# A change to a kernel

A Trainium2 kernel in raw Bass. Each change is traced through the code before it is run; then its result is given, and at the end why.

## The inputs

From the reference program:

~~~python
kernel_name = 'mk_adaln_attn_ffn_d1_seqx_r4_608ff7'
~~~

The reference program's inputs, by name, type and shape:

~~~text
x: float32 [64, 64, 512]
itok_B_0_7: int32 [64]
itok_B_0_6: int32 [64]
L0_cond_weights: float32 [8, 64, 64]
L0_attn_Wq: float32 [512, 2048]
L0_attn_Wk: float32 [512, 2048]
L0_attn_Wv: float32 [512, 2048]
L0_attn_Wb: float32 [512, 16]
L0_attn_bb: float32 [16]
L0_attn_Wg: float32 [512, 2048]
L0_attn_Wo: float32 [2048, 512]
L0_attn_qconv_w: float32 [2048, 4]
L0_attn_qconv_b: float32 [2048]
L0_attn_kconv_w: float32 [2048, 4]
L0_attn_kconv_b: float32 [2048]
L0_attn_qn_w: float32 [128]
L0_attn_qn_b: float32 [128]
L0_attn_kn_w: float32 [128]
L0_attn_kn_b: float32 [128]
L0_cond2_W: float32 [512, 512]
L0_cond2_A: float32 [8, 16, 512]
L0_cond2_Bm: float32 [8, 512, 16]
L0_cond2_scalings: float32 [8]
L0_ffn_weight: float32 [512, 512]
L0_ffn_bias: float32 [512]
~~~

## The kernel

This version passes the check below. Parts that the changes do not touch are left out, as marked.

~~~python
from contextlib import ExitStack
import concourse.bass as bass
from concourse import mybir
F32 = mybir.dt.float32
F32R = mybir.dt.float32r
BF16 = mybir.dt.bfloat16
I32 = mybir.dt.int32
ALU = mybir.AluOpType
ACT = mybir.ActivationFunctionType
AX = mybir.AxisListType
P = 128
LN_EPS = 1e-5
# ... lines 13 to 15 left out
SLOT_TILES = {
# ... lines 17 to 31 left out
    12: ([("v", 0, 2, 2), ("v", 0, 2, 3)], []),
    13: ([("o", 0, 1, 0)], [("o", 0, 1, 1)]),
    14: ([("o", 0, 1, 2), ("o", 0, 1, 3)], [("v", 0, 3, 0)]),
# ... lines 35 to 40 stand in the diff
    2: ([], [("sw", 0, None, 0)]),
    3: ([], [("sw", 0, None, 1), ("gam", 0, None, 0)]),
    4: ([("sw", 0, None, 2), ("gr", 0, None, 0)], [("sw", 0, None, 3)]),
# ... lines 44 to 51 stand in the diff
         ("xqt", -1, None, 0), ("h", -1, None, 3), ("f", -1, None, 0), ("xqt", -1, None, 1), ("small", -1, None, 1),
         ("f", -1, None, 1), ("quant", -1, None, 2), ("quant", -1, None, 3), ("xqt", -1, None, 2), ("f", -1, None, 2),
         ("xqt", -1, None, 3), ("f", -1, None, 3)]),
}
# ... lines 56 to 63 stand in the diff
OG_RING, GT_RING, Y_RING, TILE_RING = 7, 5, 5, 4
def adaln_attn_ffn(nc, x, subjects, adapters, cond_w, Wq, Wk, Wv, Wb, bb, Wg, Wo, qconv_w, qconv_b,
                   kconv_w, kconv_b, qn_w, qn_b, kn_w, kn_b, W2, A2, B2, scalings, ffn_w, ffn_b, out):
    B, L, D = x.shape
    H = Wb.shape[1]
    DK = Wq.shape[1] // H
    KC = D // P
    TOK = B * L
    GROUP = 512
    GROUPS = TOK // GROUP
    HT = GROUP // P
    ROWS = GROUP // L
    SET = 4
    SETS = H // SET
    UNITS = GROUPS * H
    HALF = GROUP // 2
    HROWS = ROWS // 2
    NAD, RANK = A2.shape[0], A2.shape[1]
    PAIRS = HT // 2
    SMALL = 10
    SLOTS = UNITS + 5
    ROWS_SP = H + 4
    assert DK == P and D == 512 and NAD * RANK == P and H == 16 and L == 64 and HT == 4 and D == SET * P
# ... lines 87 to 89 left out
    wv_parts = Wv.rearrange("(k p) (s c) -> s k p c", p=P, s=SETS)
    wo_rows = Wo.rearrange("(h p) d -> h p d", p=P)
    keep_rows = nc.dram_tensor("keep_rows", [H, TOK], F32).ap()
    parts = {n: nc.dram_tensor(f"parts_{n}", [H, P, 2, 512], F32).ap() for n in "qkgvo"}
    parts_w2 = nc.dram_tensor("parts_w2", [KC, P, 2, 512], F32).ap()
# ... lines 95 to 97 left out
    with ExitStack() as ctx:
        def sb(name, shape, dt=F32):
# ... lines 100 to 105 left out
        w_big = {n: sb(f"w{n}", [P, 2, KC, D], F32R) for n in "ov"}
# ... lines 107 to 110 left out
        y = {n: sb(f"y_{n}", [P, Y_RING, GROUP]) for n in "qk"}
        sq = {n: sb(f"sq_{n}", [P, 2, GROUP]) for n in "qk"}
# ... lines 113 to 130 left out
        ident = sb("ident", [P, P])
# ... lines 132 to 134 left out
        conv = sb("conv", [P, 2, H, 5])
        ln = {"q": sb("ln_q", [P, 3]), "k": sb("ln_k", [P, 3])}
        bb_col = sb("bb_col", [H, 1])
        ad_scale = sb("ad_scale", [P, B])
        subj_row = sb("subj_row", [1, B], I32)
        cond_pair = sb("cond_pair", [P, HT, P])
# ... lines 141 to 144 left out
        stat = bank("stat")
# ... lines 146 to 152 left out
        conv_rows, small_rows = gt[0:H, 0:2, :], gt[0:H, 2, :]
        gamma_cols = xam[0:KC, 0:P]
        TAB_LOADS, LATE_LOADS = 4 + 4 + 1, 1 + 1 + 2
        SETUP_DVE, LATE_GAMMA, LATE_TERN = 15, 9, 23
        names = """tab_in turned c_first0 c_first1 c_first2 c_first3 late_in dense_in subj_in wb_in gamma_out w2_out setup_pool setup_dve setup_act late_dve
            x_in cond_in raw_in0 raw_in1 raw_in2 raw_in3 raw_in4 keep_out keep_in0 keep_in1 rows_in out_done
            saved_q saved_k saved_g saved_v saved_o wq_in wk_in wg_in wv_in wo_in
# ... lines 160 to 166 left out
        S = {n: sem(n) for n in names}
        def tiles_at(U, at):
            g, h = divmod(U, H)
# ... lines 170 to 177 stand in the diff
        for U in range(SLOTS):
            ring_order += [t for at in range(2) for t in tiles_at(U, at) if t[0] not in NO_BANK]
            if 0 <= U - 4 < UNITS:
                ring_order.append(("pv", U - 4, 0))
        ring_no = {t: n for n, t in enumerate(ring_order)}
        def ring_bank(kind, n, t):
            return ring[ring_no[kind, n, t] % TILE_RING]
        def made(kind, n, t=0):
            no = ring_no[kind, n, t]
            return S[f"ring_mm{no % TILE_RING}"], no // TILE_RING + 1
        def taken(kind, n, t=0):
            no = ring_no[kind, n, t]
            return S[f"ring_free{no % TILE_RING}"], no // TILE_RING + 1
        def made_sem(kind, n, t=0):
            return made(kind, n, t)[0]
        def taken_sem(kind, n, t=0):
            return taken(kind, n, t)[0]
        def split_blocks(U):
# ... lines 196 to 198 left out
            return own[:2] + SPLIT_PARTS.get(U, []) + own[2:]
        split_order = [b for U in range(-1, H + 3) for b in split_blocks(U)]
        split_no = {b: n for n, b in enumerate(split_order)}
        def block_tile(name, n):
            if name in "qkg":
                return w_both[name][:, 0], w_both[name][:, 1]
            return w_big[name][:, 0, n % 4, :], w_big[name][:, 1, n % 4, :]
        def block_both(name, n):
            if name in "qkg":
                return w_both[name][:].rearrange("p t k c -> p t (k c)").bitcast(F32)
            return w_big[name][:, :, n % 4, :].bitcast(F32)
        def block_src(name, n):
            if name in "qkg":
                return w_heads[name][n]
            return wv_parts[n // 4, n % 4] if name == "v" else wo_rows[n]
        def raw_slot(name, no):
# ... lines 215 to 221 stand in the diff
            return ap.rearrange("p (i b t) -> p b i t", b=2, t=L)[:, b]
        ctx.enter_context(nc.allow_non_contiguous_dma(reason="small columns, loaded once"))
        block = ctx.enter_context(nc.Block())
        @block.sync
        def _(sp):
            def save(name, n):
                sp.dma_start(parts[name][n], block_both(name, n)).then_inc(S[f"saved_{name}"], 16)
# ... lines 229 to 243 left out
            def load_x(g):
                if g == 1:
                    sp.wait_ge(*made("sw", 0, KC - 1))
# ... lines 247 to 249 left out
            def load_cond(g):
                sp.wait_ge(*made("cond", g - 1, HT - 1))
                for b in range(ROWS):
                    subj = sp.value_load(subj_row[0:1, bass.ds(g * ROWS + b, 1)], min_val=0, max_val=cond_w.shape[0] - 1)
                    at = L * (b % 2)
                    sp.dma_start(cond_pair[at:at + L, b // 2, at:at + L], cond_w[subj]).then_inc(S["cond_in"], 16)
            def load_head(name, u):
# ... lines 257 to 259 left out
                sp.dma_start(block_both(name, u % H), parts[name][u % H]).then_inc(S[f"w{name}_in"], 16)
            def load_keep(u):
# ... lines 262 to 266 left out
                rows = keep_rows[h:h + 1, g * GROUP:(g + 1) * GROUP].rearrange("o (i b t) -> o b i t", b=2, t=L)
                for b in range(2):
                    sp.dma_start(keep[b * L:(b + 1) * L, u % 2, :].rearrange("p (i t) -> p i t", t=L),
                                 rows[:, b].broadcast_to([L, HT, L])).then_inc(S[f"keep_in{u % 2}"], 16)
            def send_means(m):
                sp.wait_ge(S["mean_kept"], m + 1)
                for j in range(4 if m else 0):
                    sp.wait_ge(S[f"m_in_{'qk'[j % 2]}{j // 2}"], 16 * m)
                sp.dma_start(m_rows, rstd[0:P:32, :]).then_inc(S["m_out"], 16)
                sp.wait_ge(S["m_out"], 16 * (m + 1))
                for j in range(4):
                    x_ = "qk"[j % 2]
# ... lines 279 to 282 left out
            def send_rstd(m):
                sp.wait_ge(S["rr"], m + 1)
                for j in range(4 if m else 0):
                    sp.wait_ge(S[f"r_in_{'qk'[j % 2]}{j // 2}"], 16 * m)
                sp.dma_start(r_rows, rstd[0:P:32, :]).then_inc(S["r_out"], 16)
                sp.wait_ge(S["r_out"], 16 * (m + 1))
                for j in range(4):
                    x_ = "qk"[j % 2]
                    sp.dma_start(sq[x_][:, j // 2, :], r_rows[j:j + 1, :].broadcast_to([P, GROUP])
                                 ).then_inc(S[f"r_in_{x_}{j // 2}"], 16)
            def load_v(s, part):
                if part == 0:
                    sp.wait_ge(*made("v", s - 1, HT - 1))
                    if s == SETS:
                        sp.wait_ge(S["saved_v"], 16 * H)
                n = (s % SETS) * SET + part
                sp.dma_start(block_both("v", n), parts["v"][n]).then_inc(S["wv_in"], 16)
            def load_o(s, part):
                if part == 0:
                    if s % SETS:
                        sp.wait_ge(*made("o", s - 1, HT - 1))
                    else:
# ... lines 305 to 314 stand in the diff
                    if g == 0:
                        sp.wait_ge(S["saved_o"], 16 * H)
                        sp.wait_ge(S["w2_out"], 64)
                sp.dma_start(block_both("o", part), parts_w2[part]).then_inc(S["wo_in"], 16)
            sp.dma_start(subj_row[:], subjects.rearrange("(o b) -> o b", o=1)).then_inc(S["subj_in"], 16)
            load_x(0)
            load_raws(2)
            sp.wait_ge(S["subj_in"], 16)
            sp.wait_ge(S["setup_pool"], 2)
            for b in range(ROWS // 2):
                subj = sp.value_load(subj_row[0:1, bass.ds(b, 1)], min_val=0, max_val=cond_w.shape[0] - 1)
                at = L * (b % 2)
                sp.dma_start(cond_pair[at:at + L, b // 2, at:at + L], cond_w[subj]).then_inc(S[f"c_first{b // 2}"], 16)
# ... lines 328 to 340 left out
            def split_traffic(U):
# ... lines 342 to 352 left out
                elif U == 5:
                    sp.wait_ge(*taken("sw", 0, KC - 1))
                    for k in range(KC):
                        sp.dma_start(parts_w2[k], block_both("o", k)).then_inc(S["w2_out"], 16)
# ... lines 357 to 359 left out
                    save_splits(split_no[blocks[-1]] + 1)
            for U in range(SLOTS):
                g, h = divmod(U, H)
# ... lines 363 to 381 stand in the diff
                if U % 2 == 0 and ROWS_SP <= U <= UNITS:
                    send_means(U // 2 - 1)
                if H <= U + 1 < UNITS:
# ... lines 385 to 391 stand in the diff
                if h == 0 and g < GROUPS:
                    sp.wait_ge(S["keep_done"], 2 * g + 2)
                    sp.dma_start(keep_rows[:, g * GROUP:(g + 1) * GROUP], keep_row_).then_inc(S["keep_out"], 16)
# ... lines 395 to 399 left out
                if h in (8, 12) and 1 <= g < GROUPS:
                    for part in range(SET):
                        load_v(g * SETS + h // 4, part)
                if h in (9, 14) and 1 <= g < GROUPS:
                    for part in range(SET):
                        load_o(g * SETS + (0 if h == 9 else 2), part)
                if H <= U + 1 < UNITS:
                    load_head("g", U + 1)
                if h in (11, 12) and 1 <= g < GROUPS:
                    for t in range(2 * h - 22, 2 * h - 20):
                        save_out(g - 1, t)
                if h == 13 and g + 1 < GROUPS:
                    load_x(g + 1)
                    load_cond(g + 1)
            for t in range(HT):
                save_out(GROUPS - 1, t)
            sp.wait_ge(S["out_done"], 16 * HT * GROUPS)
        @block.gpsimd
        def _(pool):
            G = nc.gpsimd
            pool.memset(ident[:], 0.0).then_inc(S["setup_pool"], 1)
            pool.memset(cond_pair[:], 0.0).then_inc(S["setup_pool"], 1)
            pool.memset(wb[:].bitcast(F32), 0.0).then_inc(S["setup_pool"], 1)
            pool.memset(eps_ln[:], LN_EPS).then_inc(S["setup_pool"], 1)
            pool.wait_ge(S["setup_pool"], 1)
            pool.affine_select(out=ident[:], in_=ident[:], compare_op=ALU.not_equal, fill=1.0, base=0,
                               pattern=[[-1, P]], channel_multiplier=1).then_inc(S["setup_pool"], 1)
            hot = st[:, 2:4, :].rearrange("p a b -> p (a b)")
            pool.iota(hot, pattern=[[1, NAD]], base=0, channel_multiplier=0,
                      allow_small_or_imprecise_dtypes=True).then_inc(S["setup_pool"], 1)
            pool.wait_ge(S["setup_pool"], 6)
            pool.affine_select(out=hot, in_=hot, compare_op=ALU.is_ge, fill=0.0, base=0,
                               pattern=[[-RANK, NAD]], channel_multiplier=1).then_inc(S["setup_pool"], 1)
            pool.wait_ge(S["setup_pool"], 7)
            pool.affine_select(out=hot, in_=hot, compare_op=ALU.is_ge, fill=0.0, base=RANK - 1,
                               pattern=[[RANK, NAD]], channel_multiplier=-1).then_inc(S["setup_pool"], 1)
# ... lines 436 to 449 left out
            def affine(u):
                for x_ in "qk":
                    pool.wait_ge(S[f"n_{x_}"], u + 1)
                    c = y[x_][:, u % Y_RING, :]
                    G.tensor_scalar(c, c, ln[x_][:, 2:3], ln[x_][:, 1:2], ALU.mult, ALU.add).then_inc(S[f"aff_{x_}"], 1)
            def add_bias(g, t):
                if g == 0 and t == 0:
                    pool.wait_ge(S["rows_in"], 32)
                pool.wait_ge(*made("x2", g, t))
# ... lines 459 to 462 left out
            for U in range(SLOTS):
# ... lines 464 to 477 left out
                if U % 2 == 0 and 2 <= U <= UNITS:
# ... lines 479 to 483 left out
                if g == GROUPS and h == 4:
                    for t in range(HT):
                        add_bias(g - 1, t)
                elif h in (7, 9) and 1 <= g < GROUPS:
# ... lines 488 to 490 left out
        def _(dve):
            V = nc.vector
            count = [0]
            def step(ins):
                count[0] += 1
                ins.then_inc(S["setup_dve"], 1)
                dve.wait_ge(S["setup_dve"], count[0])
            dve.wait_ge(S["setup_pool"], 8)
            step(V.tensor_scalar(mean[:], ident[:, 0:32], 0.0, 1.0 / P, ALU.mult, ALU.add))
            step(V.tensor_copy(ident_bf[:], ident[:]))
            for t in range(HT):
# ... lines 502 to 515 stand in the diff
                ins.then_inc(S["late_dve"], 1)
                dve.wait_ge(S["late_dve"], late[0])
            def adapter_scales():
# ... lines 519 to 524 left out
                late_step(V.tensor_scalar(ad_scale[:], ad_scale[:], st[:, 4, 0:1], ad_src[:, 64:65], ALU.is_equal, ALU.mult))
            def split_setup(kind, t):
                dve.wait_ge(*made(kind, 0, t))
                bank_ = ring_bank(kind, 0, t)
                if kind == "sw":
                    hi, lo = w_big["o"][:, 0, t, :], w_big["o"][:, 1, t, :]
# ... lines 531 to 538 left out
            def ternary():
                dve.wait_ge(S["setup_act"], 4)
                late_step(V.tensor_scalar(st[:, 1, :], st[:, 0, :], 1.0 / D, None, ALU.mult))
                assert late[0] == LATE_GAMMA
# ... lines 543 to 550 left out
                dve.wait_ge(*made("bt", 0))
# ... lines 552 to 555 left out
            def keep_ternary(t):
                dve.wait_ge(*made("st", 0, t))
                V.tensor_copy(tern[:, :, t * P:(t + 1) * P], ring_bank("st", 0, t)[:].bitcast(BF16)[:, 0:D]
                              .rearrange("p (k c) -> p k c", k=KC)).then_inc(taken_sem("st", 0, t), 1)
            def cond_lo(g, t):
                dve.wait_ge(S["ht_hi"], g * HT + t + 1)
                V.tensor_tensor(ht_lo[:, :, t * P:(t + 1) * P],
                                ring_bank("cond", g, t)[:].rearrange("p (k c) -> p k c", k=KC),
                                ht_hi[:, :, t * P:(t + 1) * P].bitcast(F32), ALU.subtract).then_inc(taken_sem("cond", g, t), 1)
            def keep_row(g):
# ... lines 566 to 568 left out
                if g > 1:
                    dve.wait_ge(*made("f", g - 2, HT - 1))
                row = keep_row_
                V.tensor_scalar(row, beta_row, -1.0, 1.0, ALU.mult, ALU.add).then_inc(S["keep_done"], 1)
                dve.wait_ge(S["keep_done"], 2 * g + 1)
                V.memset(rows8(row)[:, :, 0:1], 0.0).then_inc(S["keep_done"], 1)
            def beta_columns(g):
                dve.wait_ge(*made("bt", g))
                V.tensor_copy(beta_tok[:].rearrange("p i h -> p (i h)"), ring_bank("bt", g, 0)[:, 0:HT * H]
                              ).then_inc(taken_sem("bt", g), 1)
            def scale_v(s, t):
                dve.wait_ge(*made("v", s, t))
                dve.wait_ge(*taken("bt", s // SETS))
                if s > 1:
                    dve.wait_ge(*made("pv", SET * (s - 1) - 1))
# ... lines 584 to 588 left out
            def accumulate(s, t):
                dve.wait_ge(*made("o", s, t))
# ... lines 591 to 597 left out
            def adapt(g, i):
                dve.wait_ge(*made("xa", g, i))
                b0 = g * ROWS + i * HROWS
                sc = ad_scale[:, b0:b0 + HROWS].rearrange("p (b o) -> p b o", o=1)
                V.tensor_tensor(rows8(xam[:]), rows8(ring_bank("xa", g, i)[:, 0:HALF]), sc.broadcast_to([P, HROWS, L]),
                                ALU.mult).then_inc(taken_sem("xa", g, i), 1)
                dve.wait_ge(*taken("xa", g, i))
                if i:
                    dve.wait_ge(*made("h", g, 1))
# ... lines 607 to 634 left out
            def quantize(g, t):
                no = HT * g + t + 1
                a = hb[:, t % 2, :]
                V.tensor_scalar(a, a, st[:, 7, t:t + 1], QB, ALU.mult, ALU.min).then_inc(S["qa"], 1)
# ... lines 639 to 641 left out
                if t > 1:
                    dve.wait_ge(*made("xqt", g, t - 2))
                elif g + 1 < GROUPS:
                    dve.wait_ge(*made("bt", g + 1))
                V.tensor_scalar(xq[:, t % 2, :], a, ROUND, None, ALU.subtract).then_inc(S["quant"], 1)
            def scale_out(g, t):
                bank_ = ring_bank("f", g, t)
                dve.wait_ge(*made("f", g, t))
                if g == 0 and t == 0:
                    dve.wait_ge(S["rows_in"], 32)
                V.scalar_tensor_tensor(out=bank_[:], in0=bank_[:], scalar=st[:, 8, t:t + 1], in1=gamma_b,
                                       op0=ALU.mult, op1=ALU.mult).then_inc(S["scaled"], 1)
# ... lines 654 to 657 left out
            def take(U, at):
                for kind, n, t in tiles_at(U, at):
# ... lines 660 to 667 left out
                    elif kind == "gr":
                        dve.wait_ge(*made("gr", 0))
# ... lines 670 to 690 left out
            def scan(u):
                dve.wait_ge(S[f"keep_in{u % 2}"], 32 * (u // 2 + 1))
                if u:
                    dve.wait_ge(*made("pv", u - 1))
                V.tensor_tensor_scan(decay[:], keep[:, u % 2, :], ident_in[:].rearrange("p a b -> p (a b)"),
                                     0.0, ALU.mult, ALU.add).then_inc(S["scanned"], 1)
            def taps(x_, u):
# ... lines 698 to 700 left out
                for k in range(1, 4):
                    if k > 1:
                        dve.wait_ge(S[f"tap_{x_}"], 3 * u + k - 1)
                    V.scalar_tensor_tensor(out=yy[:, :, k:], in0=pp[:, :, :L - k], scalar=conv[:, i, h, 3 - k:4 - k],
                                           in1=yy[:, :, k:], op0=ALU.mult, op1=ALU.add).then_inc(S[f"tap_{x_}"], 1)
# ... lines 706 to 709 left out
            def newton(m):
                dve.wait_ge(S["seed"], m + 1)
                V.scalar_tensor_tensor(out=stat[:], in0=stat[:], scalar=LN_EPS, in1=rstd[:], op0=ALU.add, op1=ALU.mult
                                       ).then_inc(S["newton_a"], 1)
                dve.wait_ge(S["newton_a"], m + 1)
                V.tensor_tensor(stat[:], stat[:], rstd[:], ALU.mult).then_inc(S["newton_b"], 1)
                dve.wait_ge(S["newton_b"], m + 1)
                V.scalar_tensor_tensor(out=rstd[:], in0=stat[:], scalar=3.0, in1=rstd[:], op0=ALU.subtract, op1=ALU.mult
                                       ).then_inc(S["rr"], 1)
            def normalise(u):
                for x_ in "qk":
                    dve.wait_ge(S[f"r_in_{x_}{u % 2}"], 16 * (u // 2 + 1))
                    c = y[x_][:, u % Y_RING, :]
                    V.tensor_tensor(c, c, sq[x_][:, u % 2, :], ALU.mult).then_inc(S[f"n_{x_}"], 1)
            def weigh(u):
                dve.wait_ge(S["scores"], u + 1)
                dve.wait_ge(S["scanned"], u + 1)
                V.tensor_tensor(decay[:], m0[:, 0:HALF], decay[:], ALU.mult).then_inc(S["weighed"], 1)
            def gate_out(u):
                dve.wait_ge(*made("pv", u))
                dve.wait_ge(S["gated"], u + 1)
                t = gt[:, u % GT_RING, :]
                for b, bank_ in enumerate((ring_bank("pv", u, 0), m0)):
                    th = even_odd(t, b)
                    V.tensor_tensor(th, bank_[:, 0:HALF].rearrange("p (i t) -> p i t", t=L), th, ALU.mult
# ... lines 735 to 740 stand in the diff
            step(V.tensor_tensor(wb_pairs[:, :, 1, :], wb_raw, wb_pairs[:, :, 0, :].bitcast(F32), ALU.subtract))
            for U in range(SLOTS):
                if 0 <= U - 4 < UNITS:
                    scan(U - 4)
                if U % 2 == 0 and 4 <= U <= UNITS + 2:
                    normalise(U - 4)
                    normalise(U - 3)
                if U < UNITS:
                    taps("q", U)
                    taps("k", U)
                if U % 2 and 3 <= U <= UNITS + 1:
                    newton((U - 3) // 2)
                take(U, 0)
                if 0 <= U - 4 < UNITS:
                    weigh(U - 4)
                if U % 2 == 0 and 2 <= U <= UNITS:
# ... lines 757 to 759 left out
                if 0 <= U - 4 < UNITS:
                    gate_out(U - 4)
        @block.scalar
        def _(act):
# ... lines 764 to 770 left out
            def split_hi(block_):
# ... lines 772 to 778 left out
                else:
                    if n >= SET:
                        act.wait_ge(*made(name, n // SET - 1, HT - 1))
                        act.wait_ge(S[f"saved_{name}"], 16 * (n // SET * SET))
# ... lines 783 to 785 left out
            def cond_hi(g, t):
                act.wait_ge(*made("cond", g, t))
# ... lines 788 to 790 left out
            def beta_rows(g):
                act.wait_ge(*made("z", g))
                if g:
                    act.wait_ge(*made("bt", g - 1))
                if g > 1:
                    act.wait_ge(*made("xqt", g - 2, HT - 1))
                A.activation(beta_row, ring_bank("z", g, 0)[0:H, :], ACT.Sigmoid, bias=bb_col[:]
                             ).then_inc(taken_sem("z", g), 1)
            def x2_high(g, t):
                act.wait_ge(*made("x2", g, t))
                if t > 1:
                    act.wait_ge(*made("h", g, t - 2))
                elif g:
                    act.wait_ge(*made("h", g - 1, t + 2))
# ... lines 805 to 807 left out
            def dense_out(g, t):
                bank_ = ring_bank("h", g, t)
                act.wait_ge(*made("h", g, t))
# ... lines 811 to 822 left out
            def turned(g, t):
                act.wait_ge(*made("xqt", g, t))
                if t > 1:
                    act.wait_ge(*made("f", g, t - 2))
# ... lines 827 to 849 left out
            def keep_means(m):
# ... lines 851 to 853 left out
                A.activation(rstd[:], stat[:], ACT.Identity).then_inc(S["mean_kept"], 1)
            def send_means(m):
                act.wait_ge(S["mean_kept"], m + 1)
                for j in range(4 if m else 0):
                    act.wait_ge(S[f"m_in_{'qk'[j % 2]}{j // 2}"], 16 * m)
                act.dma_start(m_rows, rstd[0:P:32, :]).then_inc(S["m_out"], 16)
            def spread_means(m):
                act.wait_ge(S["m_out"], 16 * (m + 1))
                for j in range(4):
                    x_ = "qk"[j % 2]
                    if m:
                        act.wait_ge(S[f"n_{x_}"], 2 * m - 1 + j // 2)
                    act.dma_start(sq[x_][:, j // 2, :], m_rows[j:j + 1, :].broadcast_to([P, GROUP])
                                  ).then_inc(S[f"m_in_{x_}{j // 2}"], 16)
            def send_rstd(m):
                act.wait_ge(S["rr"], m + 1)
                for j in range(4 if m else 0):
                    act.wait_ge(S[f"r_in_{'qk'[j % 2]}{j // 2}"], 16 * m)
                act.dma_start(r_rows, rstd[0:P:32, :]).then_inc(S["r_out"], 16)
            def spread_rstd(m):
                act.wait_ge(S["r_out"], 16 * (m + 1))
                for j in range(4):
                    x_ = "qk"[j % 2]
                    act.dma_start(sq[x_][:, j // 2, :], r_rows[j:j + 1, :].broadcast_to([P, GROUP])
                                  ).then_inc(S[f"r_in_{x_}{j // 2}"], 16)
            def first_tap(x_, u):
                i, h = "qk".index(x_), u % H
# ... lines 881 to 883 left out
                A.activation(y[x_][:, u % Y_RING, :], pj[x_][:], ACT.Identity, scale=conv[:, i, h, 3:4], bias=conv[:, i, h, 4:5]
# ... lines 885 to 889 left out
            def seed(m):
                act.wait_ge(S["var"], m + 1)
                act.wait_ge(S["m_out"], 16 * (m + 1))
                A.activation(rstd[:], stat[:], ACT.Abs_reciprocal_sqrt, bias=eps_ln[:]).then_inc(S["seed"], 1)
            def gate(u):
                act.wait_ge(S["proj_g"], u + 1)
                if u >= GT_RING:
                    act.wait_ge(S["oglo"], u - GT_RING + 1)
                A.activation(gt[:, u % GT_RING, :], pj["g"][:], ACT.Silu).then_inc(S["gated"], 1)
            def gated_hi(u):
                act.wait_ge(*taken("pv", u))
                act.wait_ge(S["og_odd"], u + 1)
# ... lines 902 to 919 stand in the diff
            split_hi(("k", 0))
            split_hi(("g", 0))
            act.wait_ge(S["setup_dve"], SETUP_DVE)
            for U in range(SLOTS):
                blocks = split_blocks(U) if U < H + 3 else []
                if 0 <= U - 5 < UNITS:
                    gated_hi(U - 5)
                if U < UNITS:
                    first_tap("q", U)
                if U % 2 == 0 and 2 <= U <= UNITS:
                    keep_means(U // 2 - 1)
                    if U < ROWS_SP:
                        send_means(U // 2 - 1)
                for b in blocks:
                    if b[0] == "q":
# ... lines 935 to 957 stand in the diff
                if U % 2 == 0 and 2 <= U <= UNITS:
                    for u in (U - 2, U - 1):
                        squares("q", u)
# ... lines 961 to 963 left out
        def _(pe):
            T = nc.tensor
            def three(psum, pairs, start=True, stop=True):
                last = None
                for n, (lh, ll, rh, rl) in enumerate(pairs):
                    for m, (a, b) in enumerate(((lh, rh), (lh, rl), (ll, rh))):
                        last = T.matmul(psum, a, b, start=start and n == 0 and m == 0,
                                        stop=stop and n == len(pairs) - 1 and m == 2)
                return last
            pe.wait_ge(S["setup_pool"], 2)
# ... lines 974 to 977 left out
            def make_cond(g, t):
                if t == 0:
                    pe.wait_ge(S["x_in"], 16 * (g + 1))
                    if g:
                        pe.wait_ge(S["cond_in"], 16 * ROWS * g)
                if g == 0:
                    pe.wait_ge(S[f"c_first{t}"], 32)
                free_bank("cond", g, t)
                for k in range(KC):
                    mm = T.matmul(ring_bank("cond", g, t)[:, k * P:(k + 1) * P], acc[:, g % 2, t, k * P:(k + 1) * P],
                                  cond_pair[:, t, :], start=True, stop=True)
                mm.then_inc(made_sem("cond", g, t), 1)
            def make_z(g):
                pe.wait_ge(*taken("cond", g, HT - 1))
                if g == 0:
                    pe.wait_ge(S["setup_dve"], SETUP_DVE + 2)
# ... lines 994 to 997 left out
            def make_beta_columns(g):
                pe.wait_ge(*taken("z", g))
                free_bank("bt", g)
                for i in range(HT):
                    mm = T.transpose(ring_bank("bt", g, 0)[:, i * H:(i + 1) * H], beta_row[:, i * P:(i + 1) * P],
                                     ident[0:H, 0:H])
                mm.then_inc(made_sem("bt", g), 1)
            def make_v(s, t):
                if t == 0:
                    if s < SETS:
                        pe.wait_ge(S["w_split"], split_no["v", s * SET + 3] + 1)
                    else:
                        pe.wait_ge(S["wv_in"], 64 * (s - SETS + 1))
                free_bank("v", s, t)
                cols = slice(t * P, (t + 1) * P)
# ... lines 1013 to 1020 stand in the diff
                    pe.wait_ge(S["oglo"], SET * s + SET)
# ... lines 1022 to 1028 stand in the diff
                free_bank("x2", g, t)
                for k in range(KC):
                    mm = T.transpose(ring_bank("x2", g, t)[:, k * P:(k + 1) * P], acc[:, g % 2, t, k * P:(k + 1) * P], ident[:])
                mm.then_inc(made_sem("x2", g, t), 1)
            def adapter_down(g, i):
                pe.wait_ge(*taken("x2", g, 2 * i + 1))
                free_bank("xa", g, i)
# ... lines 1036 to 1047 stand in the diff
                three(ring_bank("h", g, t)[:], [(x2_hi[:, k, cols], x2_lo[:, k, cols], w2[:, 0, k, :], w2[:, 1, k, :])
                                                for k in range(KC)], stop=False)
                three(ring_bank("h", g, t)[:], [(xam_hi[:, cols], xam_lo[:, cols], b_hi[:], b_lo[:])],
                      start=False).then_inc(made_sem("h", g, t), 1)
            def turn_xq(g, t):
                pe.wait_ge(S["quant"], HT * g + t + 1)
                free_bank("xqt", g, t)
                for k in range(KC):
                    mm = T.transpose(ring_bank("xqt", g, t)[:].bitcast(BF16)[:, k * P:(k + 1) * P],
                                     xq[:, t % 2, k * P:(k + 1) * P], ident_bf[:])
                mm.then_inc(made_sem("xqt", g, t), 1)
            def ffn(g, t):
                pe.wait_ge(*taken("xqt", g, t))
                free_bank("f", g, t)
                for k in range(KC):
                    mm = T.matmul(ring_bank("f", g, t)[:], xqt[:, t % 2, k * P:(k + 1) * P], tern[:, k, :],
# ... lines 1064 to 1086 left out
            def turn_gamma():
                pe.wait_ge(S["late_dve"], LATE_GAMMA)
                free_bank("gr", 0)
                T.transpose(ring_bank("gr", 0, 0)[0:KC, 0:P], st[:, 1, :], ident[:]).then_inc(made_sem("gr", 0), 1)
# ... lines 1091 to 1116 left out
            def project(x_, u):
# ... lines 1118 to 1121 left out
                if u % H == 0:
                    pe.wait_ge(*taken("cond", u // H, HT - 1))
# ... lines 1124 to 1132 left out
            def means(m):
# ... lines 1134 to 1137 left out
                for j in range(4):
                    mm = T.matmul(stat[32 * j:32 * j + 32, :], mean[:], y["qk"[j % 2]][:, (2 * m + j // 2) % Y_RING, :],
                                  start=True, stop=True)
                mm.then_inc(S["mean_made"], 1)
            def variance(m):
# ... lines 1143 to 1145 left out
                for j in range(4):
                    mm = T.matmul(stat[32 * j:32 * j + 32, :], mean[:], sq["qk"[j % 2]][:, j // 2, :], start=True, stop=True)
                mm.then_inc(S["var"], 1)
            def score(u):
# ... lines 1150 to 1153 left out
                cq, ck = (y[x_][:, u % Y_RING, :] for x_ in "qk")
                for b in range(ROWS):
                    cols, at = slice(b * L, (b + 1) * L), L * (b % 2)
                    mm = T.matmul(m0[at:at + L, b // 2 * L:(b // 2 + 1) * L], ck[:, cols], cq[:, cols], start=True, stop=True)
                mm.then_inc(S["scores"], 1)
            def attend(u):
                s, j = divmod(u, SET)
                pe.wait_ge(S["weighed"], u + 1)
                pe.wait_ge(*taken("v", s, HT - 1))
                free_bank("pv", u)
                for b in range(ROWS):
                    at, cols = L * (b % 2), slice(b // 2 * L, (b // 2 + 1) * L)
# ... lines 1166 to 1185 stand in the diff
                    project("k", U)
                if U % 2 and 3 <= U <= UNITS + 1:
                    variance((U - 3) // 2)
                make(U, 0)
                if 0 <= U - 4 < UNITS:
                    score(U - 4)
                if U < UNITS:
                    project("g", U)
                make(U, 1)
                if 0 <= U - 4 < UNITS:
# ... lines 1196 to 1201 left out
def kernel(**inputs):
# ... lines 1203 to 1208 left out
    for name in _INS:
        a = _np.ascontiguousarray(inputs[name])
        arrays[f"in_{name}_dram"] = a
        args.append(nc.dram_tensor(f"in_{name}_dram", a.shape, _mybir.dt.from_np(a.dtype), kind="ExternalInput").ap())
    for i, (shape, dtype) in enumerate(_OUTS):
# ... lines 1214 to 1218 left out
~~~

## The check

Each version is built for the chip and then run in the instruction-level simulator with its race detector on. The run must end, and the outputs must be finite and agree with the reference within bounds. A version can fail by a data race, a semaphore race, a deadlock, NaN or inf, wrong values, a read of memory that it has not written, or a refusal by the build. The simulator fills memory that was never written with NaN and refuses most reads of bytes that still belong to an earlier tile.

## Change 1, to the kernel above

~~~diff
--- before.py
+++ after.py
@@ -35,6 +35,16 @@
     15: ([("v", 0, 3, 1), ("v", 0, 3, 2)],
          [("v", 0, 3, 3), ("cond", 1, None, 0), ("cond", 1, None, 1), ("cond", 1, None, 2), ("cond", 1, None, 3)]),
 }
+FIRST_SLOTS = {
+    7: ([("v", 0, 1, 2)], [("v", 0, 1, 3)]),
+    8: ([], [("o", 0, 0, 0)]),
+    9: ([("o", 0, 0, 1), ("o", 0, 0, 2)], [("o", 0, 0, 3)]),
+    10: ([("v", 0, 2, 0)], [("v", 0, 2, 1)]),
+    11: ([("v", 0, 2, 2)], [("v", 0, 2, 3)]),
+    12: ([], [("o", 0, 1, 0)]),
+    13: ([("o", 0, 1, 1)], [("o", 0, 1, 2)]),
+    14: ([("o", 0, 1, 3), ("v", 0, 3, 0)], [("v", 0, 3, 1)]),
+}
 FIRST_TILES = {
     0: ([], [("ad", 0, None, 0)]),
     1: ([("sa", 0, None, 0)], [("sb", 0, None, 0)]),
@@ -44,8 +54,14 @@
     5: ([("st", 0, None, 0)], [("st", 0, None, 1)]),
     6: ([("st", 0, None, 2)], [("st", 0, None, 3)]),
 }
+LAST_TILES = {
+    14: ([("o", 0, 1, 2), ("o", 0, 1, 3)], []),
+    15: ([], []),
+}
 END_TILES = {
-    0: ([("o", -1, 2, 0), ("o", -1, 2, 1)], [("o", -1, 2, 2), ("o", -1, 2, 3)]),
+    0: ([("v", -1, 3, 0), ("v", -1, 3, 1)], [("v", -1, 3, 2), ("v", -1, 3, 3)]),
+    1: ([("o", -1, 2, 0), ("o", -1, 2, 1)], []),
+    2: ([("o", -1, 2, 2), ("o", -1, 2, 3)], []),
     4: ([("o", -1, 3, 0), ("o", -1, 3, 1), ("x2", -1, None, 0), ("o", -1, 3, 2), ("x2", -1, None, 1), ("o", -1, 3, 3)],
         [("xa", -1, None, 0), ("h", -1, None, 0), ("x2", -1, None, 2), ("h", -1, None, 1), ("x2", -1, None, 3),
          ("small", -1, None, 0), ("xa", -1, None, 1), ("quant", -1, None, 0), ("quant", -1, None, 1), ("h", -1, None, 2),
@@ -56,8 +72,9 @@
 NO_BANK = ("small", "quant", "ad", "gam")
 SPLIT_PARTS = {0: [("v", 0), ("v", 1)], 1: [("v", 2), ("v", 3)], 4: [("v", 4), ("v", 5)], 5: [("v", 6), ("v", 7)],
                6: [("o", 0), ("o", 1)], 7: [("o", 2), ("o", 3)], 8: [("v", 8), ("v", 9)], 9: [("v", 10), ("v", 11)],
-               12: [("o", 4), ("o", 5), ("o", 6), ("o", 7)], 13: [("v", 12), ("v", 13)], 14: [("v", 14), ("v", 15)],
-               15: [("o", 8), ("o", 9), ("o", 10), ("o", 11)], 18: [("o", 12), ("o", 13), ("o", 14), ("o", 15)]}
+               10: [("o", 4), ("o", 5)], 11: [("o", 6), ("o", 7)], 12: [("v", 12), ("v", 13)], 13: [("v", 14), ("v", 15)],
+               14: [("o", 8), ("o", 9)], 15: [("o", 10), ("o", 11)],
+               18: [("o", 12), ("o", 13), ("o", 14), ("o", 15)]}
 RAW_SLOTS = 5
 RAW_LEAD = 2
 SAVE_LAG = 3
@@ -170,8 +187,12 @@
             none = ([], [])
             if g == GROUPS:
                 tiles = END_TILES.get(h, none)[at]
+            elif g == GROUPS - 1 and h in LAST_TILES:
+                tiles = LAST_TILES[h][at]
+            elif g == 0:
+                tiles = FIRST_SLOTS.get(h, SLOT_TILES[h])[at] + FIRST_TILES.get(h, none)[at]
             else:
-                tiles = SLOT_TILES[h][at] + (FIRST_TILES.get(h, none)[at] if g == 0 else [])
+                tiles = SLOT_TILES[h][at]
             return [(kind, (g + d) * SETS + s if s is not None else g + d, t)
                     for kind, d, s, t in tiles if 0 <= g + d < GROUPS]
         ring_order = [("cond", 0, t) for t in range(HT)]
@@ -215,7 +236,7 @@
             t = raw[no % RAW_SLOTS]
             return t.rearrange("p (k c) -> p k c", k=KC) if name in "qkg" else t
         def wo_loads(kind, n):
-            return 64 * (5 * n + 1 if kind == "h" else 5 * (n // SETS) - 3 + n % SETS)
+            return 64 * (5 * n + (0 if n == GROUPS - 1 else 1) if kind == "h" else 5 * (n // SETS) - 3 + n % SETS)
         def rows8(ap):
             return ap.rearrange("p (b t) -> p b t", t=L)
         def even_odd(ap, b):
@@ -305,10 +326,14 @@
                         sp.wait_ge(*made("h", s // SETS - 1, HT - 1))
                 n = (s % SETS) * SET + part
                 sp.dma_start(block_both("o", n), parts["o"][n]).then_inc(S["wo_in"], 16)
+            def load_last_o(part):
+                if part == 0:
+                    sp.wait_ge(*made("v", GROUPS * SETS - 1, HT - 1))
+                sp.dma_start(block_both("v", part), parts["o"][H - SET + part]).then_inc(S["wv_in"], 16)
             def load_last_w2(part):
                 if part == 0:
-                    sp.wait_ge(*made("v", GROUPS * SETS - 1, HT - 1))
-                sp.dma_start(block_both("v", part), parts_w2[part]).then_inc(S["wv_in"], 16)
+                    sp.wait_ge(*made("o", GROUPS * SETS - 2, HT - 1))
+                sp.dma_start(block_both("o", part), parts_w2[part]).then_inc(S["wo_in"], 16)
             def load_w2(g, part):
                 if part == 0:
                     sp.wait_ge(*made("o", SETS * g + SETS - 1, HT - 1))
@@ -363,19 +388,22 @@
                 if g < GROUPS and h in (0, 4) and g * SETS + h // 4 >= SETS:
                     for part in range(SET):
                         load_v(g * SETS + h // 4, part)
-                if h == (1 if g == GROUPS else 2) and g > 1:
+                if h == 2 and 1 < g < GROUPS:
                     for part in range(SET):
                         load_o(g * SETS - 1, part)
                 if h == 6 and 1 <= g < GROUPS:
                     for part in range(SET):
                         load_w2(g - 1, part)
-                if U == UNITS:
+                if U == UNITS + 1:
+                    for part in range(SET):
+                        load_last_o(part)
+                if U == UNITS + 3:
                     for part in range(SET):
                         load_last_w2(part)
                 if h == 12 and 1 <= g < GROUPS:
                     for part in range(SET):
                         load_o(g * SETS + 1, part)
-                if U < H:
+                if U < H - 1:
                     split_traffic(U)
                 if H <= U + 1 < UNITS:
                     load_head("q", U + 1)
@@ -385,7 +413,7 @@
                     load_head("k", U + 1)
                 if U % 2 and ROWS_SP <= U <= UNITS + 1:
                     send_rstd((U - 3) // 2)
-                if H <= U < H + 3:
+                if H - 1 <= U < H + 3:
                     split_traffic(U)
                 if 0 <= U - 2 < UNITS:
                     load_keep(U - 2)
@@ -502,14 +530,6 @@
                 for b in range(2):
                     half = slice(b * L, (b + 1) * L)
                     step(V.tensor_copy(ident_in[half, t, :], ident[half, half]))
-            dve.wait_ge(S["turned"], 1)
-            step(V.tensor_copy(conv[:].rearrange("p i h k -> p i k h"),
-                               stat[:, 0:10 * H].rearrange("p (i k h) -> p i k h", i=2, k=5)))
-            for i, n in enumerate("qk"):
-                step(V.tensor_copy(ln[n][:, 0:2], stat[:, 10 * H + 2 * i:10 * H + 2 * i + 2]))
-            for n in "qk":
-                step(V.tensor_scalar(ln[n][:, 2:3], ln[n][:, 0:1], -0.5, None, ALU.mult))
-            assert count[0] == SETUP_DVE, count[0]
             late = [0]
             def late_step(ins):
                 late[0] += 1
@@ -735,6 +755,14 @@
                                     ).then_inc((taken_sem("pv", u), S["og_odd"])[b], 1)
             for t in range(HT):
                 cond_lo(0, t)
+            dve.wait_ge(S["turned"], 1)
+            step(V.tensor_copy(conv[:].rearrange("p i h k -> p i k h"),
+                               stat[:, 0:10 * H].rearrange("p (i k h) -> p i k h", i=2, k=5)))
+            for i, n in enumerate("qk"):
+                step(V.tensor_copy(ln[n][:, 0:2], stat[:, 10 * H + 2 * i:10 * H + 2 * i + 2]))
+            for n in "qk":
+                step(V.tensor_scalar(ln[n][:, 2:3], ln[n][:, 0:1], -0.5, None, ALU.mult))
+            assert count[0] == SETUP_DVE, count[0]
             dve.wait_ge(S["wb_in"], 16)
             wb_pairs = wb[:, 0:2 * KC * H].rearrange("p (k t c) -> p k t c", k=KC, t=2)
             step(V.tensor_copy(wb_pairs[:, :, 0, :], wb_raw))
@@ -902,18 +930,18 @@
                 if u >= OG_RING:
                     act.wait_ge(*made("o", (u - OG_RING) // SET, HT - 1))
                 A.activation(og_hi[:, u % OG_RING, :], gt[:, u % GT_RING, :], ACT.Identity).then_inc(S["oghi"], 1)
+            act.wait_ge(S["subj_in"], 16)
+            act.wait_ge(S["setup_pool"], 2)
+            for b in range(ROWS // 2, ROWS):
+                subj = act.value_load(subj_row[0:1, bass.ds(b, 1)], min_val=0, max_val=cond_w.shape[0] - 1)
+                at = L * (b % 2)
+                act.dma_start(cond_pair[at:at + L, b // 2, at:at + L], cond_w[subj]).then_inc(S[f"c_first{b // 2}"], 16)
             for i, (cw, cb) in enumerate(((qconv_w, qconv_b), (kconv_w, kconv_b))):
                 act.dma_start(conv_rows[:, i, :], cw.rearrange("(h p) t -> h (p t)", p=P)).then_inc(S["tab_in"], 16)
                 act.dma_start(small_rows[:, i * P:(i + 1) * P], cb.rearrange("(h p) -> h p", p=P)).then_inc(S["tab_in"], 16)
             for i, w in enumerate((qn_w, qn_b, kn_w, kn_b)):
                 act.dma_start(small_rows[i:i + 1, 2 * P:3 * P], w.rearrange("(o p) -> o p", o=1)).then_inc(S["tab_in"], 16)
             act.dma_start(bb_col[:], bb.rearrange("(p o) -> p o", o=1)).then_inc(S["tab_in"], 16)
-            act.wait_ge(S["subj_in"], 16)
-            act.wait_ge(S["setup_pool"], 2)
-            for b in range(ROWS // 2, ROWS):
-                subj = act.value_load(subj_row[0:1, bass.ds(b, 1)], min_val=0, max_val=cond_w.shape[0] - 1)
-                at = L * (b % 2)
-                act.dma_start(cond_pair[at:at + L, b // 2, at:at + L], cond_w[subj]).then_inc(S[f"c_first{b // 2}"], 16)
             split_hi(("q", 0))
             for t in range(HT):
                 cond_hi(0, t)
@@ -935,23 +963,23 @@
                         split_hi(b)
                 if U < UNITS:
                     first_tap("k", U)
-                if U % 2 == 0 and 2 <= U < ROWS_SP:
-                    spread_means(U // 2 - 1)
                 if U % 2 and 3 <= U <= UNITS + 1:
                     seed((U - 3) // 2)
                 if U < UNITS:
                     silu("q", U)
                     silu("k", U)
+                if U % 2 == 0 and 2 <= U < ROWS_SP:
+                    spread_means(U // 2 - 1)
                 if U % 2 and 3 <= U < ROWS_SP:
                     send_rstd((U - 3) // 2)
                 take(U, 0)
                 for b in blocks:
                     if b[0] == "k":
                         split_hi(b)
+                if U < UNITS:
+                    gate(U)
                 if U % 2 and 3 <= U < ROWS_SP:
                     spread_rstd((U - 3) // 2)
-                if U < UNITS:
-                    gate(U)
                 for b in blocks:
                     if b[0] in "vog":
                         split_hi(b)
@@ -1013,8 +1041,11 @@
                 three(ring_bank("v", s, t)[:], [(ht_hi[:, k, cols], ht_lo[:, k, cols], w_big["v"][:, 0, k, :], w_big["v"][:, 1, k, :])
                                                 for k in range(KC)]).then_inc(made_sem("v", s, t), 1)
             def make_o(s, t):
+                wo = w_big["v" if s == GROUPS * SETS - 1 else "o"]
                 if t == 0:
-                    if s < SETS:
+                    if s == GROUPS * SETS - 1:
+                        pe.wait_ge(S["wv_in"], 64 * (GROUPS - 1) * SETS + 64)
+                    elif s < SETS:
                         pe.wait_ge(S["w_split"], split_no["o", s * SET + 3] + 1)
                     else:
                         pe.wait_ge(S["wo_in"], wo_loads("o", s))
@@ -1022,7 +1053,7 @@
                 free_bank("o", s, t)
                 cols = slice(t * P, (t + 1) * P)
                 three(ring_bank("o", s, t)[:], [(og_hi[:, (SET * s + j) % OG_RING, cols], og_lo[:, (SET * s + j) % OG_RING, cols],
-                                                 w_big["o"][:, 0, j, :], w_big["o"][:, 1, j, :]) for j in range(SET)]
+                                                 wo[:, 0, j, :], wo[:, 1, j, :]) for j in range(SET)]
                       ).then_inc(made_sem("o", s, t), 1)
             def turn_x2(g, t):
                 pe.wait_ge(*taken("o", SETS * g + SETS - 1, t))
@@ -1036,12 +1067,9 @@
                 three(ring_bank("xa", g, i)[:, 0:HALF], [(a_hi[:, k, :], a_lo[:, k, :], x2_hi[:, k, :], x2_lo[:, k, :])
                                                          for k in range(KC)]).then_inc(made_sem("xa", g, i), 1)
             def dense(g, t):
-                w2 = w_big["v" if g == GROUPS - 1 else "o"]
+                w2 = w_big["o"]
                 if t == 0:
-                    if g == GROUPS - 1:
-                        pe.wait_ge(S["wv_in"], 64 * (GROUPS - 1) * SETS + 64)
-                    else:
-                        pe.wait_ge(S["wo_in"], wo_loads("h", g))
+                    pe.wait_ge(S["wo_in"], wo_loads("h", g))
                 pe.wait_ge(S["xam_lo"], 2 * g + t // 2 + 1)
                 free_bank("h", g, t)
                 cols = slice(t % 2 * P, t % 2 * P + P)
@@ -1166,20 +1194,22 @@
                     mm = T.matmul((ring_bank("pv", u, 0), m0)[b % 2][:, cols], v[at:at + L, s % 2, b // 2, j * P:(j + 1) * P],
                                   decay[at:at + L, cols], start=True, stop=True)
                 mm.then_inc(made_sem("pv", u), 1)
-            pe.wait_ge(S["tab_in"], 16 * TAB_LOADS)
             pe.wait_ge(S["setup_pool"], 5)
-            for i in range(2):
-                for k in range(5):
-                    rows = (conv_rows[:, i, :].rearrange("h (p t) -> h t p", t=4)[:, k, :] if k < 4
-                            else small_rows[:, i * P:(i + 1) * P])
-                    T.transpose(stat[:, (5 * i + k) * H:(5 * i + k + 1) * H], rows, ident[0:H, 0:H])
-            T.transpose(stat[:, 10 * H:10 * H + 4], small_rows[0:4, 2 * P:3 * P], ident[0:4, 0:4]).then_inc(S["turned"], 1)
+            def turn_tables():
+                pe.wait_ge(S["tab_in"], 16 * TAB_LOADS)
+                for i in range(2):
+                    for k in range(5):
+                        rows = (conv_rows[:, i, :].rearrange("h (p t) -> h t p", t=4)[:, k, :] if k < 4
+                                else small_rows[:, i * P:(i + 1) * P])
+                        T.transpose(stat[:, (5 * i + k) * H:(5 * i + k + 1) * H], rows, ident[0:H, 0:H])
+                T.transpose(stat[:, 10 * H:10 * H + 4], small_rows[0:4, 2 * P:3 * P], ident[0:4, 0:4]).then_inc(S["turned"], 1)
             for t in range(HT):
                 make_cond(0, t)
-            pe.wait_ge(S["setup_dve"], SETUP_DVE)
             for U in range(SLOTS):
                 if U < UNITS:
                     project("q", U)
+                if U == 0:
+                    turn_tables()
                 if U % 2 == 0 and 2 <= U <= UNITS:
                     means(U // 2 - 1)
                 if U < UNITS:
~~~

### Trace

1. The hunks, in order.
- `FIRST_SLOTS` is new: it gives tile lists for slots 7 to 14 of group 0 (kinds v and o), so it changes ring order and PSUM ring banks.
- `LAST_TILES` and `END_TILES`: the last v set moves into slot UNITS, and o set -2 into UNITS+1 and UNITS+2.
- `SPLIT_PARTS`: v and o weight blocks are split at other slots.
- `tiles_at` selects among the tables.
- `wo_loads`: the count for the last `h` changes.
- `load_last_o`, `load_last_w2` and their calls: the last o weights go to `w_big["v"]` (`wv_in`), W2 to `w_big["o"]` (`wo_in`).
- `split_traffic` placement changes for U = 15.
- The DVE table copies (conv, ln) move after `cond_lo`.
- ACT: the cond DMAs move before the table DMAs. `spread_means` goes after silu, and `gate` before `spread_rstd`.
- `make_o` and `dense` exchange weight buffers for the last group.
- PE: the table transposes move after `project("q", 0)`, and `pe.wait_ge(S["setup_dve"], SETUP_DVE)` goes away.

2. Tile coverage of group 0. `FIRST_SLOTS.get(h, SLOT_TILES[h])[at]` replaces whole slots.
- Slot 7: v(1,2), v(1,3).
- Slot 8: o(0,0). Slot 9: o(0,1), o(0,2), o(0,3).
- Slot 10: v(2,0), v(2,1). Slot 11: v(2,2), v(2,3).
- Slot 12: o(1,0). Slot 13: o(1,1), o(1,2).
- Slot 14: o(1,3), v(3,0), then v(3,1).
- Slot 15 has no entry in `FIRST_SLOTS`, so `SLOT_TILES[15]` applies: `([("v", 0, 3, 1), ("v", 0, 3, 2)], [("v", 0, 3, 3), ...cond])`.

Tile v(3,1) thus stands in slot 14 and again in slot 15. In the old table slot 14 held only `("v", 0, 3, 0)` of v set 3, and each tile appeared once there.

3. Does the duplicate collapse harmlessly? `ring_order` is a list, so it holds both entries. `ring_no = {t: n for n, t in enumerate(ring_order)}` keeps the later index. Call the first position a. The order around it is:
- a-3: pv(9)
- a-2: o(1,3)
- a-1: v(3,0)
- a: v(3,1)
- a+1: pv(10), appended because U-4 = 10
- a+2: v(3,1)
- a+3: v(3,2)
- a+4: v(3,3)

So `ring_no["v",3,1]` is a+2, and nothing resolves to a.

4. PE in slot 14. `make_v(3,1)` uses bank (a+2)%4. The body of `free_bank` is left out. The names `taken`/`ring_free` and the `no // TILE_RING + 1` counts make its purpose a wait for the take of index no-4, here a-2. That is o(1,3), taken by `accumulate` in slot 14, so the wait is met. The matmul increments `ring_mm[(a+2)%4]`, and DVE increments `ring_free[(a+2)%4]`. The counters of bank a%4 get nothing for position a.

5. PE in slot 15. The second `make_v(3,1)` finds its wait already met and writes the same bank again. v(3,2) at a+3 needs the take of a-1, v(3,0), which happened. v(3,3) at a+4 uses bank a%4 and needs `ring_free[a%4]` to reach a//4 + 1. With a = 4k + r, positions r, r+4, ... up to a-4 supply k increments. Position a should have supplied number k+1, but its take went to bank (a+2)%4. PE therefore waits for k+1 with k present.

6. Could another engine supply it later? The next users of bank a%4 are a+4 itself and a+8 onward. Each take of those waits on `made`, which comes from PE instructions behind the blocked one. DVE's `scale_v(3,3)` waits on `ring_mm[a%4]`, also short and also from PE. PE cannot pass, since its stream is in order. Nothing printed gives the missing increment, so the cycle closes.

7. Is there a race before that? The second v(3,1) matmul overwrites a bank that DVE's first `scale_v(3,1)` may still read. Its bank wait is satisfied by o(1,3) alone. The second DVE take waits for a count that the first matmul already met. Between the two makes PE passes attend(10), projections and variance(6). The printed waits among these, such as `weighed` for unit 10, precede DVE's second take of slot 14. Some waits of `project` and `variance` are left out. This pair looks unordered, so a race report ahead of the stall is a real alternative; the stall does not depend on timing.

8. Splits. v blocks 12 to 15 are split at U = 12 and 13 after `made("v", 2, 3)` in slot 11. o blocks 4 to 7 are split at 10 and 11 after o(0,3) in slot 9. o blocks 8 and 9 at U = 14 wait for o(1,3), made in slot 14's first half. These agree with the new table.

9. The end. o set 4G-2, the last on `w_big["o"]`, needs `wo_loads` of 5(G-1)-3+2 = 5(G-1)-1 loads of 64. The last W2 is next: 5(G-1). The formula gives `5n + 0` with n = G-1, so they agree. `load_last_w2` waits for `made("o", GROUPS * SETS - 2, HT - 1)`, the last reader of `w_big["o"]`. `load_last_o` waits for the last v tile, and `make_o` waits for `wv_in` at 64(G-1)·4 + 64, the load after the v loads. The v tiles dropped from slots 14 and 15 of the last group reappear in `END_TILES[0]`, four in all.

10. The startup move. The DVE steps count 2 + 8 + 1 + 2 + 2 = 15 at the assert, matching `SETUP_DVE`. `project("q", 0)` needs `cond_lo(0, 3)`, which DVE issues before it waits on `turned`; PE issues `turn_tables` right after, so there is no cycle. ACT still waits for `SETUP_DVE` before any `first_tap` or `gate`, so `conv` and the `gt` rows holding the tables are safe. `means(0)` comes at U = 2, behind y tiles from those taps, so it also follows the reads of `stat`.

11. ACT reorder. `gate(3)` waits for `proj_g` 4, and PE reaches it with no need of `spread_rstd(0)`. At U = 5, score(1) needs normalise(1), fed by `spread_rstd(0)` at U = 3. At U = 6, score(2) needs `spread_rstd(1)` from U = 5. At U = 4, silu(4) needs taps that follow normalise(0) and (1), again fed from U = 3. No cycle arises here.

12. Weighing. The duplicate v(3,1) shifts one release to the wrong ring bank, and PE should stop for ever at v(3,3) in slot 15 of group 0, on every schedule. The overwrite of v(3,1) is a second fault close before it, and it may be reported first. The forecast is a deadlock, with a data race as runner-up.

Verdict before the run: it deadlocks (chance of passing: 3 in 100).

### Result

The version failed with a data race.

~~~text
PsumBankConflict: PSUM bank conflict (core 0): PE WRITE(ring2) and the earlier DVE READ(ring2) both use PSUM bank 6, partitions 0-31, and nothing orders them: the earlier instruction is DVE instruction #270 and engine PE is only synchronized with DVE instructions through #269.
Prior Instruction I-6003 : DVE TensorTensor wait:S[ring_mm0]>=11 out=[dt.float32@v_set+2560:[[4096, 128], [1, 512]]] in=[dt.float32@ring2_set:[[512, 128], [1, 512]], dt.float32@beta_tok_set+28:[[64, 128], [1, 4], [0, 128]]] op=AluOpType.mult  update:S[ring_free2]++1
Current Instruction I-16875 :  PE Matmult wait:S[ring_free2]>=12 out=[dt.float32@ring2_set:[[512, 128], [1, 512]]] in=[dt.float32r@wv_set:[[4096, 128], [1, 512]], dt.float32r@ht_hi_set+128:[[2048, 128], [1, 128]]] start_tensor_calc=True stop_tensor_calc=False tile_size=(128, 128) tile_position=(0, 0) 
~~~

## Trying a fix

Steps 2 and 7: `ht_hi_set+128` and `beta_tok_set+28` mark v(3,1). Its second make again asks `ring_free2` for 12, o(1,3)'s release (position 46), while DVE #270, the first take, would give 13. Slot 15 of group 0 needs its own entry without v(3,1).

~~~diff
--- before.py
+++ after.py
@@ -45,4 +45,6 @@
     13: ([("o", 0, 1, 1)], [("o", 0, 1, 2)]),
     14: ([("o", 0, 1, 3), ("v", 0, 3, 0)], [("v", 0, 3, 1)]),
+    15: ([("v", 0, 3, 2)],
+         [("v", 0, 3, 3), ("cond", 1, None, 0), ("cond", 1, None, 1), ("cond", 1, None, 2), ("cond", 1, None, 3)]),
 }
 FIRST_TILES = {
~~~

Every v and o tile of group 0 then stands once. v(3,1) keeps position 48, pv(10) 49, v(3,2) 50 and v(3,3) 51, so each release reaches the bank that the next make waits on, and the stall at v(3,3) goes too. The four cond tiles keep their order. What remains is a second fault behind this one, in the end tiles or in left-out split and save lines; the printed counts there agree, so a pass is likely. Chance of passing: 82 in 100.

The patched version passed the check.

The run confirms the entry: no race and no stall, though it was not run on a chip. It cures the fault, adds no wait and gives up no part of the change. In the patched version `ring_no` gives v(3,1) 48, its first entry in the list; in the failing version it gave 50. That every v and o tile of group 0 stands once rests partly on slots 0 to 6 of `SLOT_TILES`, which are left out. The moved end tiles, weight loads and startup lines passed together, none tested alone.

## Why change 1 failed

The deciding rule, from the code and the message, is that a bank's rewrite must be ordered after its last read, by the reader's release or by other waits that reach that read. Before the change each tile stood once, so the wait for the release four positions back did this. The PSUM page of the Trainium skill says that a TensorE write at the same time as a VectorE read in one bank and quadrant raises `PSUM_COLLISION` and mostly spoils the read; whether the two overlap on a chip depends on timing.

The trace in hindsight. Step 12 went wrong. It ranked the stall first, though it granted that the overwrite might be reported before it. Step 7 already had the exact pair, but left it at "looks unordered" and set it behind the stall because the stall "does not depend on timing". The detector asks whether anything orders the pair, so its report needs no unlucky timing.

PE's stream settles the rank. The second `make_v(3, 1)` opens `make(15, 0)`, while the stall sits later, at v(3,3). The printed `weighed` wait reaches only `weigh(10)`, which DVE likely issues before the second half of its slot 14 takes, a call that stands in left-out lines. The waits in `project` and `variance` are not all printed, and the message shows that they do not cover DVE #270.

The stall of steps 5 and 6 follows from the counts: v(3,3) at index 52 needs thirteen releases of ring bank 0 and would find twelve. The failing run ended before it. The patched version has neither fault, because the duplicate is gone.

To carry over. When a schedule table overrides another slot by slot, check that every tile appears exactly once across the merged slots. If a duplicate breaks both a bank's ordering and its count, follow the writer's stream and rank first the unordered access it meets before the wait that cannot be met.
